# A change to a kernel

A Trainium2 kernel in raw Bass. Each change is traced through the code before it is run; then its result is given, and at the end why.

## The inputs

From the reference program:

~~~python
kernel_name = 'mk_hybrid_d1_jaxref_r4_f16a58'
~~~

The reference program's inputs, by name, type and shape:

~~~text
L0_attn_a_x: float32 [1, 2048, 512]
L0_attn_a_Wq: float32 [384, 512]
L0_attn_a_Wk: float32 [384, 512]
L0_attn_a_Wv: float32 [768, 512]
L0_attn_a_Wa: float32 [6, 512]
L0_attn_a_Wb: float32 [6, 512]
L0_attn_a_A_log: float32 [6]
L0_attn_a_dt_bias: float32 [6]
L0_attn_a_conv_q_w: float32 [384, 1, 4]
L0_attn_a_conv_k_w: float32 [384, 1, 4]
L0_attn_a_conv_v_w: float32 [768, 1, 4]
L0_attn_a_Wg: float32 [768, 512]
L0_attn_a_norm_w: float32 [128]
L0_attn_a_Wo: float32 [512, 768]
L0_attn_b_nu_log: float32 [64]
L0_attn_b_theta_log: float32 [64]
L0_attn_b_B_re: float32 [64, 512]
L0_attn_b_B_im: float32 [64, 512]
L0_attn_b_C_re: float32 [512, 64]
L0_attn_b_C_im: float32 [512, 64]
L0_attn_b_D: float32 [512]
L0_ffn_gate_w: float32 [32, 512]
L0_ffn_gate_bias: float32 [32]
L0_ffn_w1: float32 [32, 512, 256]
L0_ffn_w2: float32 [32, 256, 512]
L0_ffn_w3: float32 [32, 512, 256]
L0_ffn_shared_gate: float32 [512, 512]
L0_ffn_shared_up: float32 [512, 512]
L0_ffn_shared_down: float32 [512, 512]
~~~

## The kernel

This version passes the check below. Parts that the changes do not touch are left out, as marked.

~~~python
from contextlib import ExitStack
import numpy as np
import concourse.bass as bass
from concourse import mybir
F32 = mybir.dt.float32
BF16 = mybir.dt.bfloat16
U32 = mybir.dt.uint32
ALU = mybir.AluOpType
ACT = mybir.ActivationFunctionType
AX = mybir.AxisListType
T = 2048
D = 512
NT = 16
H = 6
DK = 64
E = 32
# ... lines 17 to 20 left out
C_ID, C_TRI, C_STRI = 0, 128, 256
C_BONE = 384
C_IOTA = C_BONE + 2
C_SGN = C_IOTA + 128
C_U = C_SGN + 2
C_L = C_U + 16
C_TOK = C_L + 16
C_N = C_TOK + 16
BK, RG, NP = 32, 4, 96
NW, NBF, NOB, NXN = 5, 4, 3, 4
# ... lines 31 to 37 stand in the diff
    c = np.zeros((128, C_N), np.float32)
    r = np.arange(128)
    s, t = r[:, None], r[None, :]
    c[:, C_ID:C_ID + 128] = s == t
    c[:, C_TRI:C_TRI + 128] = s <= t
    c[:, C_STRI:C_STRI + 128] = s < t
    c[:64, C_BONE] = 1
    c[64:, C_BONE + 1] = 1
    c[:, C_IOTA:C_IOTA + 128] = np.arange(128)
    c[:, C_TOK:C_TOK + 16] = s + 128 * np.arange(16) - 2 * T
# ... lines 48 to 60 left out
class Steps:
    def __init__(self, sem, names, by=1):
        self.sem, self.names, self.by, self.n = sem, names.split(), by, 0
    def at(self, name, i):
        return self.sem, self.by * (i * len(self.names) + self.names.index(name) + 1) if i >= 0 else 0
    def did(self, name, i):
        self.n += self.by
        assert (self.sem, self.n) == self.at(name, i), (name, i)
        return self.sem, self.by
# ... lines 70 to 73 left out
        self.engine, self.seen = engine, {}
    def wait_ge(self, sem, value):
        if value > self.seen.get(sem, 0):
            self.engine.wait_ge(sem, value)
            self.seen[sem] = value
def program(nc, a, out):
    ctx = ExitStack()
    with ctx:
# ... lines 82 to 85 left out
        def steps(name, what, by=1):
            return Steps(sem(name), what, by)
        def sb(name, shape, dt=F32, c=ctx):
            return c.enter_context(nc.sbuf_tensor(name, shape, dt))
        PS = ctx.enter_context(nc.psum_tensor("PS", [128, 8, 512], F32))
        X = sb("X", [128, NT, D])
        CON = sb("CON", [128, C_N])
        ones = sb("ones", [128, 128])
        ident = CON[:, C_ID:C_ID + 128]
        triu = CON[:, C_TRI:C_TRI + 128]
        stri = CON[:, C_STRI:C_STRI + 128]
# ... lines 97 to 102 left out
        c2 = sb("c2", [128, 4])
# ... lines 104 to 152 left out
        gs = sb("gs", [128, H, 128], c=att)
# ... lines 154 to 174 left out
        V_XN = steps("v_xn", "st0 st1 ag0 ag1 var xn0 xn1 za b1 b2 nb sp g")
# ... lines 176 to 200 left out
        V_OUT = steps("v_out", "X S o0 o1 o2 o3 s0 m0 s1 m1 qs ss ms0 ms1 ms2 n0 n1 x st ag")
# ... lines 202 to 205 left out
        V_TAB = steps("v_tab", "sp m1 m2 m3 c4 t1 t2 t3 t4 t5 t6 u")
        V_ROT = steps("v_rot", "a w0 w1 b w2 w3 c w4 w5")
        A_ROT = steps("a_rot", "s1 s0")
        W13 = sb("W13", [128, NW, 4, 512])
        sth = sb("sth", [128, 2, 512])
        smap = sb("smap", [128, 2 * E])
# ... lines 212 to 216 left out
        sc = sb("sc", [128, NT, E])
# ... lines 218 to 221 left out
        W2 = sb("W2", [128, NW, 2, 512])
        shT = sb("shT", [128, 4, 512])
        wslot = smap[:, E:2 * E]
        ring = W13[:, :, :, :].rearrange("p s k n -> p (s k n)")
        xr = ring[:, 0:2 * T].rearrange("p (s k n) -> p s k n", s=2, k=4)
        Ct, St = ring[:, 2 * T:3 * T], ring[:, 3 * T:4 * T]
        xl = ring[:, 4 * T:5 * T].rearrange("p (s n) -> p s n", s=4)
        ring2 = W2[:, :, :, :].rearrange("p s k n -> p (s k n)")
        BW = ring2[:, 0:1024].rearrange("p (j k n) -> p j k n", j=2, k=4)
# ... lines 231 to 237 stand in the diff
        cm2 = sb("cm2", [128, 4, 4, 4], c=gat)
        cnt = sb("cnt", [128, 4, 4], c=gat)
        v8 = sb("v8", [128, 4, 8], c=gat)
        i8 = sb("i8", [128, 4, 8], U32, c=gat)
        i8f = sb("i8f", [128, 4, 8], c=gat)
        ws = sb("ws", [128, 4], c=gat)
        msk = sb("msk", [128, 4, E], c=gat)
        cum = sb("cum", [128, 5, E], c=gat)
        tmp = sb("gtmp", [128, 4, 4, E], c=gat)
        pk = sb("pk", [128, 4, 4], c=gat)
        wk = sb("wk", [128, 4, 4], c=gat)
        onepos = sb("onepos", [128, 2, 4, 128], c=gat)
        oe = sb("oe", [128, 2, 4, 2 * E], c=gat)
        gat.close()
        exp = ExitStack()
        Bf = sb("Bf", [128, NBF, D], c=exp)
        BT = sb("BT", [128, 2, 4, 128], c=exp)
        eth = sb("eth", [128, 2, 256], c=exp)
        hT = sb("hT", [128, 2, 2, 128], c=exp)
        OB = sb("OB", [128, NOB, D], c=exp)
        exp.close()
        pad1 = sb("pad1", [128, PAD1])
        XN = sb("XN", [128, NXN, D])
        XNT = sb("XNT", [128, 4, 1536])
        SW = sb("SW", [128, 2, 4, D])
# ... lines 263 to 277 left out
        d_xi = [sem(f"d_xi{n}") for n in range(4)]
        d_bw, d_ct, d_dd, d_rot = (sem(n) for n in ("d_bw", "d_ct", "d_dd", "d_rot"))
        V_NV = steps("v_nv", "var")
        G_NV = steps("g_nv", "rstd")
        V_NX = steps("v_nx", "xn")
        P_NX = steps("p_nx", "xt")
        A_NX = steps("a_nx", "xt")
        P_LG = steps("p_lg", "lg")
        P_SH = steps("p_sh", "h0 h1 h2 h3 d0 d1 d2 d3")
# ... lines 287 to 293 stand in the diff
        P_TU, P_HI, P_DN = steps("p_tu", "t"), steps("p_hi", "h"), steps("p_dn", "d")
        A_BT, A_TH, A_OB = steps("a_bt", "bt"), steps("a_th", "th"), steps("a_ob", "ob")
        V_EX = steps("v_ex", "g h")
        V_LI = steps("v_li", "c0 c1 d")
        V_FR = steps("v_fr", "st ag")
        V_FN = steps("v_fn", "re nm")
        A_FS, A_FX, A_FT = steps("a_fs", "sd"), steps("a_fx", "xl"), steps("a_ft", "xt")
        P_FR = steps("p_fr", "xt")
        P_BK = steps("p_bk", "u0 u1 y0 y1 y2 y3")
# ... lines 303 to 327 left out
        def idle(*_):
# ... lines 329 to 345 left out
        def sp_attention(e, w):
            e.dma_start(CON[:, :], a["consts"]).then_inc(d_con, 16)
# ... lines 348 to 360 left out
            last = f"a{BK - 2}"
            for ch in range(NT):
# ... lines 363 to 367 left out
                w.wait_ge(*G_SOL.at(last, ch - 1))
                e.dma_start(nn[0:NP, :, :].rearrange("p s t -> p (s t)"), nbd.rearrange("k h s t -> (k h) (s t)").unsqueeze(0).to_broadcast([RG, 24, BK * BK])).then_inc(*d_nn.did("in", ch))
                w.wait_ge(*d_uw.at("out", ch - 1))
                e.dma_start(uu[0:NP, :, :], a["unit"].rearrange("p (i t) -> p i t", t=BK)).then_inc(*d_ui.did("in", ch))
                w.wait_ge(*G_SOL.at(last, ch))
# ... lines 373 to 379 left out
        def pe_attention(e, w):
# ... lines 381 to 400 left out
            def proj(B, half, b):
# ... lines 402 to 431 left out
                if half == 1 and b == 9:
                    w.wait_ge(*A_NRM.at("sq", B))
                    w.wait_ge(*bank7[0])
                    for j in range(6):
                        for cl in range(2):
                            o0 = cl * 12 + (j // 3) * 6 + j % 3
                            ins = e.matmul(PS[:, 7, o0:o0 + 4:3], sq[:, j, cl * 128:cl * 128 + 128], CON[:, C_BONE:C_BONE + 2], start=True, stop=True)
# ... lines 439 to 506 left out
            def outp(ch, b):
# ... lines 508 to 541 left out
                if b in (3, 5):
# ... lines 543 to 545 left out
                    w.wait_ge(*(V_OUT.at("o2", ch) if gr else bank2[0]))
# ... lines 547 to 558 left out
                if b == 11:
                    w.wait_ge(*V_OUT.at("s1", ch))
# ... lines 561 to 565 left out
                if 12 <= b < 15:
# ... lines 567 to 571 left out
                    for h in (2 * (b - 12), 2 * (b - 12) + 1):
                        if h == 3:
                            w.wait_ge(*A_OUT.at("oT1", ch))
                        ins = e.matmul(PS[:, 5, :], gs[:, h, :], WO[:, h, :], start=h == 0, stop=h == 5)
                    if b == 14:
                        ins.then_inc(*P_OUT.did("wo", ch))
            def tail(s, b):
# ... lines 579 to 586 left out
                if s >= 18 and b == 9:
# ... lines 588 to 594 left out
                    ins.then_inc(*P_LG.did("lg", r))
                    bank2[0] = A_GT.at("sc", r)
            beats((xn, proj, prep, solve, outp, tail))
        def act_attention(e, w):
# ... lines 599 to 678 left out
            def outp(ch, b):
# ... lines 680 to 690 left out
                if b in (4, 6):
# ... lines 692 to 694 left out
                    e.activation(grp(gs, gr), PS[:, 2 + 3 * gr, 0:384], ACT.Tanh, scale=0.5).then_inc(*A_OUT.did(f"g{gr}", ch))
                if b == 8:
                    w.wait_ge(*V_OUT.at("m1", ch))
                    e.activation(gs[:, :, :], o[:, :, :], ACT.Square).then_inc(*A_OUT.did("sq", ch))
                if b == 11:
                    w.wait_ge(*V_OUT.at("ss", ch))
                    for gr in range(2):
                        w.wait_ge(*P_OUT.at(f"oT{gr}", ch))
                        e.activation(grp(gs, gr), PS[:, 5 + gr, 0:384], ACT.Copy).then_inc(*A_OUT.did(f"oT{gr}", ch))
            def tables(s, b):
                def col(j):
                    return LS[:, j:j + 1]
                if s == CONST_SLOT and b == 9:
                    w.wait_ge(d_ls, 16)
                    e.activation(c2[:, 2:3], col(1), ACT.Exp).then_inc(*A_TAB.did("th", 0))
                    e.activation(c2[:, 0:1], col(0), ACT.Abs).then_inc(*A_TAB.did("e1", 0))
                    w.wait_ge(*A_TAB.at("e1", 0))
                    e.activation(c2[:, 0:1], c2[:, 0:1], ACT.Exp, scale=-1.0).then_inc(*A_TAB.did("e2", 0))
                    w.wait_ge(*A_TAB.at("e2", 0))
                    e.activation(c2[:, 1:2], c2[:, 0:1], ACT.Ln, bias=1.0).then_inc(*A_TAB.did("ln", 0))
                if s == CONST_SLOT and b == 13:
                    w.wait_ge(*V_TAB.at("sp", 0))
                    e.activation(c2[:, 1:2], c2[:, 1:2], ACT.Exp).then_inc(*A_TAB.did("x1", 0))
                    w.wait_ge(*A_TAB.at("x1", 0))
                    e.activation(col(2), c2[:, 1:2], ACT.Exp, scale=-1.0).then_inc(*A_TAB.did("x2", 0))
                if s == CONST_SLOT + 1 and b == 1:
                    w.wait_ge(*V_TAB.at("m3", 0))
# ... lines 722 to 738 left out
            def tail(s, b):
# ... lines 740 to 756 left out
                if s >= 18 and b == 10:
                    r = s - 18
                    w.wait_ge(*P_OUT.at("wo", 11))
                    w.wait_ge(*P_LG.at("lg", r))
                    e.activation(sc[:, 4 * r:4 * r + 4, :], PS[:, 2, 0:128].rearrange("p (i n) -> p i n", n=E), ACT.Exp, scale=-1.0).then_inc(*A_GT.did("sc", r))
            beats((xn, proj, prep, solve, outp, tail))
        def dve_attention(e, w):
            w.wait_ge(d_con, 16)
            e.tensor_copy(unitb[:, :], ident).then_inc(*V_INI.did("unit", 0))
            def xn(B, b):
                tt = two(B)
                if b == 0:
# ... lines 769 to 775 left out
                    e.tensor_scalar(rstd[:, tt], bmv[:, tt, 1], 1e-5, None, ALU.add).then_inc(*V_XN.did("var", B))
# ... lines 777 to 782 left out
                if b == 13:
# ... lines 784 to 787 left out
                    e.tensor_tensor(z2, ab[:, :, 0:H], SM[:, 0:H].unsqueeze(1).to_broadcast([128, 2, H]), ALU.add).then_inc(*V_XN.did("za", B))
                if b == 14:
# ... lines 790 to 800 left out
                    e.scalar_tensor_tensor(g[:, tt, :], sp[:, tt, :], -1.0, ea[:, :].unsqueeze(1).to_broadcast([128, 2, H]), ALU.mult, ALU.mult).then_inc(*V_XN.did("g", B))
# ... lines 802 to 855 left out
            def prep(ch, b):
# ... lines 857 to 863 left out
                if b == 2:
# ... lines 865 to 868 left out
                    e.tensor_tensor(kh[:, :, :, :], PS[:, 3, 0:384].rearrange("p (j g d) -> p j g d", d=DK, g=2),
                                    rn[:, ch, 6:12].rearrange("p (g j) -> p j g", g=2).unsqueeze(3).to_broadcast([128, 3, 2, DK]), ALU.mult).then_inc(*V_PREP.did("kh", ch))
# ... lines 871 to 889 left out
            def solve(ch, b):
# ... lines 891 to 894 left out
                for gr in range(2):
                    pb = PS[:, gr, 0:384]
                    hs = slice(3 * gr, 3 * gr + 3)
                    if b == 11:
                        w.wait_ge(*P_SOL.at(f"k{gr}", ch))
                        e.tensor_tensor(KT[:, hs, :], ident.unsqueeze(1).to_broadcast([128, 3, 128]), pb.rearrange("p (h n) -> p h n", n=128), ALU.add).then_inc(*V_SOL.did(f"K{gr}", ch))
# ... lines 901 to 909 left out
            def outp(ch, b):
# ... lines 911 to 920 left out
                if b == 2:
# ... lines 922 to 931 left out
                    for gr in range(2):
                        e.tensor_tensor(o[:, 3 * gr:3 * gr + 3, :], PS[:, 5 + gr, 0:384].rearrange("p (h n) -> p h n", n=128),
                                        eG[:, ch, 3 * gr:3 * gr + 3].unsqueeze(2).to_broadcast([128, 3, 128]), ALU.mult).then_inc(*V_OUT.did(f"o{gr}", ch))
# ... lines 935 to 939 left out
                if b in (5, 7):
# ... lines 941 to 943 left out
                    e.scalar_tensor_tensor(grp(gs, gr), grp(gs, gr), 1.0, pg, ALU.add, ALU.mult).then_inc(*V_OUT.did(f"s{gr}", ch))
                    w.wait_ge(*V_OUT.at(f"s{gr}", ch))
                    w.wait_ge(*V_OUT.at(f"o{2 + gr}", ch))
                    e.tensor_tensor(grp(o, gr), grp(o, gr), grp(gs, gr), ALU.mult).then_inc(*V_OUT.did(f"m{gr}", ch))
# ... lines 948 to 951 left out
                if b == 9:
                    w.wait_ge(*A_OUT.at("sq", ch))
                    w.wait_ge(*V_OUT.at("n1", ch - 1))
                    e.tensor_reduce(ms[:, :], gs[:, :, :], AX.X, ALU.add).then_inc(*V_OUT.did("ss", ch))
# ... lines 956 to 961 left out
                if b == 10:
                    w.wait_ge(*G_OUT.at("ms", ch))
                    for gr in range(2):
                        e.tensor_tensor(o[:, 3 * gr:3 * gr + 3, :], o[:, 3 * gr:3 * gr + 3, :], ms[:, 3 * gr:3 * gr + 3].unsqueeze(2).to_broadcast([128, 3, 128]), ALU.mult).then_inc(*V_OUT.did(f"n{gr}", ch))
# ... lines 966 to 973 left out
            def tables(s, b):
                def col(j):
                    return LS[:, j:j + 1]
                if s == CONST_SLOT and b == 11:
                    w.wait_ge(*A_TAB.at("ln", 0))
                    e.scalar_tensor_tensor(c2[:, 1:2], col(0), 0.0, c2[:, 1:2], ALU.max, ALU.add).then_inc(*V_TAB.did("sp", 0))
                if s == CONST_SLOT and b == 15:
                    w.wait_ge(*A_TAB.at("x2", 0))
                    e.tensor_tensor(col(3), col(2), col(2), ALU.mult).then_inc(*V_TAB.did("m1", 0))
                    w.wait_ge(*V_TAB.at("m1", 0))
                    e.tensor_scalar(col(3), col(3), -1.0, 1.0, ALU.mult, ALU.add).then_inc(*V_TAB.did("m2", 0))
                    w.wait_ge(*V_TAB.at("m2", 0))
                    e.tensor_scalar(col(3), col(3), 0.0, None, ALU.max).then_inc(*V_TAB.did("m3", 0))
                if s == CONST_SLOT + 1 and b == 3:
                    w.wait_ge(*A_TAB.at("sq", 0))
                    e.tensor_tensor(col(4), col(3), CON[:, C_SGN:C_SGN + 1], ALU.mult).then_inc(*V_TAB.did("c4", 0))
                    e.tensor_scalar(c2[:, 2:3], c2[:, 2:3], 0.15915494309189535, None, ALU.mult).then_inc(*V_TAB.did("t1", 0))
                    w.wait_ge(*V_TAB.at("t1", 0))
                    e.tensor_scalar(c2[:, 3:4], c2[:, 2:3], MAGIC, -MAGIC, ALU.add, ALU.add).then_inc(*V_TAB.did("t2", 0))
                    w.wait_ge(*V_TAB.at("t2", 0))
                    e.tensor_tensor(c2[:, 2:3], c2[:, 2:3], c2[:, 3:4], ALU.subtract).then_inc(*V_TAB.did("t3", 0))
                    w.wait_ge(*V_TAB.at("t3", 0))
                    e.tensor_scalar(c2[:, 3:4], c2[:, 2:3], 4096.0, None, ALU.mult).then_inc(*V_TAB.did("t4", 0))
                    w.wait_ge(*V_TAB.at("t4", 0))
                    e.tensor_scalar(c2[:, 3:4], c2[:, 3:4], MAGIC, -MAGIC, ALU.add, ALU.add).then_inc(*V_TAB.did("t5", 0))
                    w.wait_ge(*V_TAB.at("t5", 0))
                    e.tensor_scalar(col(5), c2[:, 3:4], 1.0 / 4096, None, ALU.mult).then_inc(*V_TAB.did("t6", 0))
                    w.wait_ge(*V_TAB.at("t6", 0))
                    e.tensor_tensor(col(6), c2[:, 2:3], col(5), ALU.subtract).then_inc(*V_TAB.did("u", 0))
# ... lines 1003 to 1025 left out
                if part == (1, 13):
                    w.wait_ge(*A_ROT.at("s1", n))
# ... lines 1028 to 1031 left out
            def tail(s, b):
                tables(s, b)
                if (s, b) in ((17, 5), (20, 0)):
# ... lines 1035 to 1037 left out
                    e.tensor_scalar(rstd[:, ii], bmv[:, ii, 1], 1e-5, None, ALU.add).then_inc(*V_NV.did("var", n))
# ... lines 1039 to 1046 left out
        def pool_attention(e, w):
            e.memset(pw[:, :], -0.5).then_inc(*G_INI.did("pw", 0))
            def xn(B, b):
                if b == 0:
                    w.wait_ge(*G_INI.at("pw", 0))
                    w.wait_ge(*V_XN.at("var", B))
# ... lines 1053 to 1077 left out
            def prep(ch, b):
                if b == 4:
# ... lines 1080 to 1082 left out
                    e.tensor_tensor(kd[:, ch % 2, :, :, :], kh[:, :, :, :], dG[:, ch, :].rearrange("p (g j) -> p j g", g=2).unsqueeze(3).to_broadcast([128, 3, 2, DK]), ALU.mult).then_inc(*G_PREP.did("kd", ch))
# ... lines 1084 to 1090 left out
            def substitute(ch, i):
                for s in range((BK - 1) * i // 10, (BK - 1) * (i + 1) // 10):
# ... lines 1093 to 1099 left out
                    e.tensor_tensor(t, uu[0:NP, 0:r, s:s + 1].to_broadcast([NP, r, c]), nn[0:NP, s:s + 1, s + 1:BK].to_broadcast([NP, r, c]), ALU.mult).then_inc(*G_SOL.did(f"m{s}", ch))
# ... lines 1101 to 1108 left out
                    e.tensor_tensor(ms[:, :], ms[:, :], pw[:, 0:6], ALU.pow).then_inc(*G_OUT.did("pow", ch))
# ... lines 1110 to 1112 left out
            def tail(s, b):
                if (s, b) in ((17, 5), (20, 0)):
                    n = s // 20
                    ii = (slice(0, 12), slice(12, 15))[n]
                    w.wait_ge(*V_NV.at("var", n))
                    e.tensor_tensor(rstd[:, ii], rstd[:, ii], pw[:, ii], ALU.pow).then_inc(*G_NV.did("rstd", n))
            beats((xn, proj, prep, solve, outp, tail))
        def attention_done(w):
            w.wait_ge(*P_OUT.at("wo", NT - 1))
            w.wait_ge(*V_OUT.at("ag", NT - 1))
            w.wait_ge(*A_OUT.at("oT1", NT - 1))
# ... lines 1124 to 1138 stand in the diff
                        if s < 4 and b % 3 == 0:
                            front(4 * s + b // 3)
                        if b == 7:
                            var(m, s - 1)
                        if b >= 8:
                            norm(m, 4 * (s - 1) + b - 8)
                    if s > 0 and b == 0:
                        shared(r - 1, 12)
# ... lines 1147 to 1157 stand in the diff
                if x + 2 < E:
                    turn(m, x + 2)
                if 0 <= x + 1 < E:
                    hidden(m, x + 1)
                if x >= 0:
                    down(m, x)
        def experts_done(w, m):
            w.wait_ge(*A_OB.at("ob", m * E + E - 1))
            w.wait_ge(*P_DN.at("d", m * E + E - 1))
# ... lines 1167 to 1172 left out
        def sp_mixture(e, w, m):
# ... lines 1174 to 1178 left out
                e.dma_start(W2[:, s, :, :], w2v[x]).then_inc(*d_w2[s].did("in", y // NW))
            def norm(m, i):
                if i < NT:
                    q = NT * m + i
                    w.wait_ge(*V_NX.at("xn", q))
                    e.dma_start(xnd[i * 128:i * 128 + 128, :], XN[:, q % NXN, :]).then_inc(*d_xn[q % NXN].did("out", q // NXN))
            def shared(r, b):
                if r not in LATE:
                    for tl in ((0, 1) if b == 11 else (2, 3) if b == 12 else ()):
# ... lines 1188 to 1194 stand in the diff
                        load(m * E + x)
            def down(m, x):
                if x + NW < E:
                    w.wait_ge(*P_DN.at("d", m * E + x))
                    load(m * E + x + NW)
            if m == 0:
                attention_done(w)
                e.dma_start(GB[:, :], a["gb"]).then_inc(d_gb, 16)
                for r in LATE:
                    for i in range(4 * r, 4 * r + 4):
                        base(0, i)
            else:
                w.wait_ge(*P_TU.at("t", E - 1))
                w.wait_ge(*P_HI.at("h", E - 1))
                w.wait_ge(*P_DN.at("d", E - 1))
                for j in range(2):
                    e.dma_start(BW[:, j, :, :], a[("bt", "btsw")[j]].rearrange("(c p) n -> p c n", p=128)).then_inc(d_bw, 16)
                for j in range(2):
                    e.dma_start(CWt[:, j, :], a[("ct", "ctsw")[j]]).then_inc(d_ct, 16)
                e.dma_start(DD[:, :], a["dvec"]).then_inc(d_dd, 16)
                for j in range(2):
                    w.wait_ge(*d_tb[j].at("out", 3))
                    e.dma_start((Ct, St)[j], tabs[j]).then_inc(d_rot, 16)
# ... lines 1218 to 1224 stand in the diff
            def norm(m, i):
                if i < NT:
                    q = NT * m + i
                    w.wait_ge(*V_NX.at("xn", q))
                    w.wait_ge(*bank0[0])
                    for k in range(4):
                        ins = e.transpose(cols(PS[:, 0, :], k), cols(XN[:, q % NXN, :], k), ident)
                    ins.then_inc(*P_NX.did("xt", q))
                    bank0[0] = A_NX.at("xt", q)
            def shared(r, b):
# ... lines 1235 to 1252 left out
                    if j == 1:
                        ins.then_inc(*P_SH.did(f"h{f}", r))
                for tl, fs in {8: ((0, (0, 1, 2)),), 9: ((1, (0, 1, 2)),), 10: ((0, (3,)), (1, (3,)), (2, (0, 1, 2, 3))), 11: ((3, (0, 1, 2, 3)),)}.get(b, ()):
                    w.wait_ge(d_sw[2], 16)
                    w.wait_ge(*V_SH.at(f"h{2 + tl // 2}", r))
                    for f in fs:
                        w.wait_ge(*V_SH.at(f"h{f}", r))
                        ins = e.matmul(PS[:, 4 + tl, :], shT[:, f, tl * 128:tl * 128 + 128], SD[:, f, :], start=f == 0, stop=f == 3)
                    if fs[-1] == 3:
# ... lines 1262 to 1286 stand in the diff
            def front(i):
                w.wait_ge(*A_FX.at("xl", i))
                w.wait_ge(*bank0[0])
                for k in range(4):
                    ins = e.transpose(cols(PS[:, 0, :], k), cols(xl[:, i % 4, :], k), ident)
                ins.then_inc(*P_FR.did("xt", i))
                bank0[0] = A_FT.at("xt", i)
            def back(n, b):
                u = n % 2
                if b < 2:
                    w.wait_ge(d_bw, 32)
# ... lines 1298 to 1327 left out
            def hidden(m, x):
# ... lines 1329 to 1332 left out
                w.wait_ge(*V_MAP.at("map", m))
                w.wait_ge(*V_EX.at("h", y - 2))
                for f in range(4):
                    for k in range(4):
                        ins = e.matmul(PS[:, bank, f * 128:f * 128 + 128], W13[:, y % NW, k, f * 128:f * 128 + 128], BT[:, x % 2, k, :], start=k == 0, stop=k == 3)
                ins.then_inc(*P_HI.did("h", y))
            def down(m, x):
                y = m * E + x
                w.wait_ge(*V_EX.at("h", y))
                w.wait_ge(*d_w2[y % NW].at("in", y // NW))
                w.wait_ge(*A_OB.at("ob", y - 2))
                w.wait_ge(*V_SH.at("x3", 7 if m else LATE[0] - 1))
# ... lines 1345 to 1351 stand in the diff
                if i < NT:
                    w.wait_ge(*P_NX.at("xt", NT * m + i))
                    w.wait_ge(*P_SH.at("h3", i // 4 if m else -1))
                    w.wait_ge(*P_LG.at("lg", 4 * m - 1))
                    e.activation(xntc(i * 128, i * 128 + 128), PS[:, 0, :].rearrange("p (k n) -> p k n", k=4), ACT.Copy).then_inc(*A_NX.did("xt", NT * m + i))
            def shared(r, b):
                if b < 8 and b % 2 == 1:
                    f = b // 2
                    w.wait_ge(*P_SH.at(f"h{f}", r))
                    w.wait_ge(*(V_SH.at(f"h{f - 2}", r) if f > 1 else V_SH.at(f"h{f + 2}", r - 1)))
# ... lines 1362 to 1368 stand in the diff
            def front(i):
                def sd(i):
                    w.wait_ge(*V_FR.at("ag", i))
                    w.wait_ge(*G_INI.at("eps", 0))
                    e.activation(rstd[:, i:i + 1], bmv[:, i, 1:2], ACT.Sqrt, bias=eps[:, :]).then_inc(*A_FS.did("sd", i))
                if i == 0:
                    experts_done(w, 0)
                    sd(0)
                if i + 1 < NT:
# ... lines 1378 to 1389 left out
            def hidden(m, x):
                y = m * E + x
                w.wait_ge(*P_HI.at("h", y))
                w.wait_ge(*V_EX.at("h", y - 2))
                e.activation(eth[:, x % 2, :], PS[:, 2 + x % 2, 0:256], ACT.Tanh, scale=0.5).then_inc(*A_TH.did("th", y))
            def down(m, x):
                y = m * E + x
                w.wait_ge(*P_DN.at("d", y))
                w.wait_ge(*d_acc.at("out", y - NOB))
# ... lines 1399 to 1405 stand in the diff
                return LS[:, j:j + 1]
            def var(m, n):
                ii = slice(4 * n, 4 * n + 4) if m else slice(NT - 1, NT)
                w.wait_ge(*(V_BK.at("a3", n) if m else V_OUT.at("ag", NT - 1)))
                w.wait_ge(*A_FX.at("xl", 4 * n + 3 if m else -1))
                e.tensor_scalar(rstd[:, ii], bmv[:, ii, 1], 1e-5, None, ALU.add).then_inc(*V_NV.did("var", 3 + n if m else 2))
            def norm(m, i):
                if i < NT:
                    q = NT * m + i
# ... lines 1415 to 1418 left out
            def shared(r, b):
# ... lines 1420 to 1426 left out
                    e.tensor_tensor(shT[:, f, :], s, pu, ALU.mult).then_inc(*V_SH.did(f"h{f}", r))
                for tl in ((0, 1) if b == 11 else (2, 3) if b == 12 else ()):
                    i = 4 * (r % 4) + tl
                    w.wait_ge(*P_SH.at(f"d{tl}", r))
                    w.wait_ge(*V_NX.at("xn", 4 * r + tl))
                    if r in LATE:
                        w.wait_ge(d_xi[r], 16)
                    e.scalar_tensor_tensor(X[:, i, :], PS[:, 4 + tl, :], 0.5, X[:, i, :], ALU.mult, ALU.add).then_inc(*V_SH.did(f"x{tl}", r))
            def gate(r, p):
# ... lines 1436 to 1443 stand in the diff
                scn = sc[:, 4 * n:4 * n + 4, :]
                sbg = sbi[:, :, :].rearrange("p i (g n) -> p i g n", g=4)
                gi = gsum[:, :, :].unsqueeze(3).to_broadcast([128, 4, 4, 4])
# ... lines 1447 to 1453 stand in the diff
                    after("s1")
                    e.reciprocal(scn, scn).then_inc(*V_GT.did("sc", r))
                    after("sc")
                    e.tensor_tensor(sbi[:, :, :], scn, GB[:, :].unsqueeze(1).to_broadcast([128, 4, E]), ALU.add).then_inc(*V_GT.did("sb", r))
                    after("sb")
                    for i in range(4):
# ... lines 1460 to 1466 stand in the diff
                    e.tensor_tensor(cmp[:, :, :, :], gi, gj, ALU.is_ge).then_inc(*V_GT.did("ge", r))
                    e.tensor_tensor(cm2[:, :, :, :], gi, gj, ALU.is_gt).then_inc(*V_GT.did("gt", r))
                    after("ge")
                    e.tensor_tensor(cmp[:, :, :, :], cmp[:, :, :, :], cu, ALU.mult).then_inc(*V_GT.did("gu", r))
                    after("gt")
                    e.tensor_tensor(cm2[:, :, :, :], cm2[:, :, :, :], cl, ALU.mult).then_inc(*V_GT.did("gl", r))
                    after("gl")
                    e.tensor_tensor(cmp[:, :, :, :], cmp[:, :, :, :], cm2[:, :, :, :], ALU.add).then_inc(*V_GT.did("gc", r))
                    after("gc")
                    e.tensor_reduce(cnt[:, :, :], cmp[:, :, :, :], AX.X, ALU.add).then_inc(*V_GT.did("cr", r))
                    after("cr")
# ... lines 1478 to 1484 stand in the diff
                    ins.then_inc(*V_GT.did("v8", r))
                    after("v8")
                    for i in range(4):
                        ins = e.max_index(i8[:, i, :], v8[:, i, :], sbi[:, i, :])
                    ins.then_inc(*V_GT.did("i8", r))
                    after("i8")
# ... lines 1491 to 1500 stand in the diff
                    after("m1")
                    e.tensor_tensor(msk[:, :, :], msk[:, :, :], oh[:, 2, :, :], ALU.add).then_inc(*V_GT.did("m2", r))
                    after("m2")
                    e.tensor_tensor(msk[:, :, :], msk[:, :, :], oh[:, 3, :, :], ALU.add).then_inc(*V_GT.did("mk", r))
                    if n == 0:
                        e.memset(cum[:, 0, :], 0.0).then_inc(*V_GT.did("c0", r))
                    else:
                        after("c4", r - 1)
                        e.tensor_copy(cum[:, 0, :], cum[:, 4, :]).then_inc(*V_GT.did("c0", r))
# ... lines 1510 to 1522 stand in the diff
                    e.tensor_reduce(wk[:, :, :], tmp[:, :, :, :], AX.X, ALU.add).then_inc(*V_GT.did("w", r))
                    after("w")
                    e.tensor_reduce(ws[:, :], wk[:, :, :].rearrange("p k i -> p i k"), AX.X, ALU.add).then_inc(*V_GT.did("ws", r))
                    after("ws")
                    e.tensor_scalar(ws[:, :], ws[:, :], 1e-20, None, ALU.add).then_inc(*V_GT.did("we", r))
                    after("we")
# ... lines 1529 to 1551 stand in the diff
                    if i // 4 in LATE:
                        w.wait_ge(*V_SH.at(f"x{i % 4}", i // 4))
                    w.wait_ge(*V_NX.at("xn", NT - 1))
                    e.bn_stats(bst[:, i, :], X[:, i, :]).then_inc(*V_FR.did("st", i))
                    w.wait_ge(*V_FR.at("st", i))
                    e.bn_aggr(bmv[:, i, :], bst[:, i, :]).then_inc(*V_FR.did("ag", i))
                if i == 0:
                    experts_done(w, 0)
                    w.wait_ge(d_ct, 32)
                    e.tensor_scalar(CWt[:, 0, :], CWt[:, 0, :], CON[:, C_SGN:C_SGN + 1], None, ALU.mult).then_inc(*V_LI.did("c0", 0))
                    e.tensor_scalar(CWt[:, 1, :], CWt[:, 1, :], -1.0, None, ALU.mult).then_inc(*V_LI.did("c1", 0))
# ... lines 1563 to 1573 left out
            def back(n, b):
# ... lines 1575 to 1581 left out
                if b == 2:
# ... lines 1583 to 1589 left out
                    e.tensor_tensor_scan(gst[:, u, :], col(2).to_broadcast([128, 512]), rr[:, :], init, ALU.mult, ALU.add).then_inc(*V_BK.did("g", n))
# ... lines 1591 to 1600 left out
                    e.bn_stats(bst[:, i, :], X[:, i, :]).then_inc(*V_BK.did(f"s{j}", n))
                    w.wait_ge(*V_BK.at(f"s{j}", n))
                    e.bn_aggr(bmv[:, i, :], bst[:, i, :]).then_inc(*V_BK.did(f"a{j}", n))
            def hidden(m, x):
                y = m * E + x
                s, bank = eth[:, x % 2, :], 2 + x % 2
                w.wait_ge(*A_TH.at("th", y))
                e.scalar_tensor_tensor(s, s, 1.0, PS[:, bank, 0:256], ALU.add, ALU.mult).then_inc(*V_EX.did("g", y))
                w.wait_ge(*V_EX.at("g", y))
                w.wait_ge(*P_DN.at("d", y - 2))
# ... lines 1611 to 1617 stand in the diff
                ii = slice(4 * n, 4 * n + 4) if m else slice(NT - 1, NT)
                w.wait_ge(*V_NV.at("var", 3 + n if m else 2))
                e.tensor_tensor(rstd[:, ii], rstd[:, ii], pw[:, ii], ALU.pow).then_inc(*G_NV.did("rstd", 3 + n if m else 2))
            def back(n, b):
                if b == 2:
# ... lines 1623 to 1628 stand in the diff
                e.indirect_dma_start(
                    out=Bf[:, y % NBF, :], out_offset=None, in_=xnd, in_offset=bass.IndirectOffsetOnAxis(ap=slot[:, x:x + 1], axis=0),
                    bounds_check=T - 1, oob_is_err=False).then_inc(*d_bf[y % NBF].did("in", y // NBF))
            def turn(m, x):
                if x == 0:
                    w.wait_ge(*V_MAP.at("map", m))
                    e.memset(Bf[:, :, :], 0.0).then_inc(*G_BF.did("zero", m))
                    w.wait_ge(*G_BF.at("zero", m))
                    for s in range(NXN):
# ... lines 1638 to 1640 left out
                if x + NBF < E:
                    gather(m, x + NBF)
            def down(m, x):
                y = m * E + x
                w.wait_ge(*A_OB.at("ob", y))
                w.wait_ge(*d_base.at("out", NT * m + NT - 1))
                w.wait_ge(*d_acc.at("out", y - 1))
                e.indirect_dma_start(
                    out=ymix[m], out_offset=bass.IndirectOffsetOnAxis(ap=slot[:, x:x + 1], axis=0), in_=OB[:, y % NOB, :], in_offset=None,
# ... lines 1650 to 1656 stand in the diff
        def _(e):
            w = Queue(e)
            act_attention(e, w)
            for m in range(2):
                act_mixture(e, w, m)
        @block.sync
        def _(e):
            w = Queue(e)
            sp_attention(e, w)
# ... lines 1666 to 1687 left out
def layout(i):
# ... lines 1689 to 1698 left out
    br, bi, cr, ci = (f("attn_b_" + n).T for n in ("B_re", "B_im", "C_re", "C_im"))
    lsm = _np.stack([cat([f("attn_b_nu_log")] * 2), cat([f("attn_b_theta_log")] * 2)], 1)
    d = {
# ... lines 1702 to 1705 left out
        "bt": cat([br, bi], 1), "btsw": cat([bi, br], 1), "ct": cat([cr, ci]), "ctsw": cat([ci, cr]),
# ... lines 1707 to 1725 left out
~~~

## The check

Each version is built for the chip and then run in the instruction-level simulator with its race detector on. The run must end, and the outputs must be finite and agree with the reference within bounds. A version can fail by a data race, a semaphore race, a deadlock, NaN or inf, wrong values, a read of memory that it has not written, or a refusal by the build. The simulator fills memory that was never written with NaN and refuses most reads of bytes that still belong to an earlier tile.

## Change 1, to the kernel above

~~~diff
--- before.py
+++ after.py
@@ -31,7 +31,7 @@
 BEATS = 16
 CONST_SLOT, ROT_SLOTS = 3, (5, 8, 11, 14)
 PAD0, PAD1 = 104, 6912
-GATE = 13
+GATE_STEPS = dict(ld=0, lg=0, sc=0.2, p1=0.4, p2=0.7, p3=1, p4=1.5, pos=3, p6=3.5, p7=4, o0=4.2, o1=4.7, o2=5.2, o3=5.7, m0=5.5, m1=6, m2=6.5, m3=7, add=7.4, map=7.5)
 LATE = (2, 3)
 TURNS = {(17 + n // 4, (8 + 2 * n) if n < 4 else 1 + 2 * (n % 4)): n for n in range(NT - 1)}
 def shape_constants():
@@ -231,7 +231,7 @@
         CWt, bu, gst, pr = (ring2[:, 1024 * i:1024 * i + 1024].rearrange("p (j n) -> p j n", j=2) for i in range(1, 5))
         gat = ExitStack()
         sbi = sb("sbias", [128, 4, E], c=gat)
-        oh = sb("oh", [128, 4, 4, E], c=gat)
+        oh2 = sb("oh", [128, 2, 4, 4, E], c=gat)
         m8 = sb("m8", [128, 4, 4, 8], c=gat)
         gsum = sb("gsum", [128, 4, 4], c=gat)
         cmp = sb("cmp", [128, 4, 4, 4], c=gat)
@@ -287,7 +287,8 @@
         A_SH = steps("a_sh", "t0 t1 t2 t3")
         V_SH = steps("v_sh", "g0 h0 g1 h1 g2 h2 g3 h3 x0 x1 x2 x3")
         A_GT = steps("a_gt", "sc")
-        V_GT = steps("v_gt", "s1 sc sb m8 gs ge gt gu gl gc cr cn sm v8 i8 if oh m1 m2 mk c0 c1 c2 c3 c4 p q u w ws we wr wk o0 o1 o2 o3 add")
+        V_GT = steps("v_gt", "s1 sc sb m8 gs ge gt gu gl gc cr cn sm v8 i8 if oh m1 m2 mk c0 c1 c2 c3 c4 p q u w ws we wr wk")
+        V_GA, G_GT = steps("v_ga", "add"), steps("g_gt", "o0 o1 o2 o3")
         V_MAP = steps("v_map", "map")
         P_GT = steps("p_gt", "pos m0 m1 m2 m3")
         G_BF = steps("g_bf", "zero")
@@ -1124,15 +1125,21 @@
             w.wait_ge(*G_OUT.at("ms", NT - 1))
             for j in range(2):
                 w.wait_ge(*d_tb[j].at("out", 3))
-        def mixture_beats(m, var, norm, shared, gate, front, back):
+        def gate_beat(m, n, step):
+            t = GATE_STEPS[step]
+            if m == 0:
+                if n == 3 and step in ("lg", "sc"):
+                    return 3 + t
+                return (0, 5.25, 10, 14.75)[n] + t + (0.5 if n == 0 and t >= 3 else 0)
+            return 12 * (n + 2) + (t if n == 3 else 1.5 * t)
+        def mixture_beats(m, var, norm, shared, gate, front, back, mine="", last=2):
+            events = sorted((gate_beat(m, n, step), n, step) for n in range(4) for step in mine.split() if step != "map" or n == 3)
             if m == 0:
                 var(m, 3)
-            pieces = 4 * GATE
-            done = 0
             for s in range(2) if m == 0 else range(6):
                 r = s + 2 * m
                 for b in range(12):
-                    if m == 0 and s == 0 and b == 2:
+                    if m == 0 and s == 0 and b == last:
                         norm(m, NT - 1)
                     if m == 1 and 1 <= s < 5:
                         back(s - 1, b)
@@ -1147,11 +1154,9 @@
                     shared(r, b)
                     if m == 1 and s == 0 and b >= 8:
                         front(b - 8)
-                    due = min(pieces, pieces * (12 * s + b + 1) // 22) if m == 0 else max(0, GATE * (12 * (s - 2) + b + 1) // 12)
-                    while done < due:
-                        gate(4 * m + done // GATE, done % GATE)
-                        done += 1
-            gate(4 * m + 4, 0)
+                    while events and events[0][0] < 12 * s + b + 1:
+                        t, n, step = events.pop(0)
+                        gate(4 * m + n, step)
             shared(r, 12)
         def expert_beats(m, turn, hidden, down):
             for x in range(-2, E):
@@ -1188,7 +1193,7 @@
                         w.wait_ge(*V_SH.at(f"x{tl}", r))
                         base(r // 4, 4 * (r % 4) + tl)
             def gate(r, p):
-                if r == 4 * m + (2 if m == 0 else 3) and p == 0:
+                if r == 4 * m + (2 if m == 0 else 3):
                     if m == 1:
                         recurrence_done(w)
                     for x in range(NW):
@@ -1218,7 +1223,7 @@
                 experts_done(w, 0)
                 for n in range(4):
                     e.dma_start(X[:, 4 * n:4 * n + 4, :], yd[512 * n:512 * n + 512, :].rearrange("(i p) n -> p i n", p=128)).then_inc(d_xi[n], 16)
-            mixture_beats(m, idle, norm, shared, gate, idle, idle)
+            mixture_beats(m, idle, norm, shared, gate, idle, idle, "ld")
             expert_beats(m, idle, idle, down)
         def pe_mixture(e, w, m):
             bank0 = [A_BT.at("bt", m * E - 2)]
@@ -1262,25 +1267,24 @@
                         ins.then_inc(*P_SH.did(f"d{tl}", r))
             def gate(r, p):
                 n = r - 4 * m
-                if n == 4:
-                    return
-                if p == 0 and r > 2:
+                if p == "lg" and r > 2:
                     w.wait_ge(*A_NX.at("xt", 4 * r + 3))
-                    w.wait_ge(*V_GT.at("add", r - 1))
+                    w.wait_ge(*(A_GT.at("sc", 2) if r == 3 else V_GA.at("add", r - 1)))
                     if r == 4:
                         w.wait_ge(*V_EX.at("h", E - 2))
                     for i in range(4 * n, 4 * n + 4):
                         for k in range(4):
                             ins = e.matmul(PS[:, 2, i % 4 * E:i % 4 * E + E], xntc(i * 128, i * 128 + 128)[:, k, :], GW[:, k, :], start=k == 0, stop=k == 3)
                     ins.then_inc(*P_LG.did("lg", r))
-                if p == 5:
+                if p == "pos":
                     w.wait_ge(*V_GT.at("c3", r))
-                    w.wait_ge(*A_GT.at("sc", max(r, 2)))
+                    w.wait_ge(*V_GA.at("add", r - 1))
+                    w.wait_ge(*A_GT.at("sc", max(r, 3)))
                     e.matmul(PS[:, 2, 256:384], stri, msk[:, :, :].rearrange("p i n -> p (i n)"), start=True, stop=False)
                     e.matmul(PS[:, 2, 256:384], ones[:, :], cum[:, 0:4, :].rearrange("p i n -> p (i n)"), start=False, stop=True).then_inc(*P_GT.did("pos", r))
-                if 8 <= p < 12:
-                    i = p - 8
-                    w.wait_ge(*V_GT.at(f"o{i}", r))
+                if p in ("m0", "m1", "m2", "m3"):
+                    i = int(p[1])
+                    w.wait_ge(*G_GT.at(f"o{i}", r))
                     for k in range(4):
                         ins = e.matmul(PS[:, 2, 384:384 + 2 * E], onepos[:, i % 2, k, :], oe[:, i % 2, k, :], start=i == 0 and k == 0, stop=i == 3 and k == 3)
                     ins.then_inc(*P_GT.did(f"m{i}", r))
@@ -1345,7 +1349,7 @@
                 for k in range(2):
                     ins = e.matmul(PS[:, 4 + x % 2, :], hT[:, x % 2, k, :], W2[:, y % NW, k, :], start=k == 0, stop=k == 1)
                 ins.then_inc(*P_DN.did("d", y))
-            mixture_beats(m, idle, norm, shared, gate, front, back)
+            mixture_beats(m, idle, norm, shared, gate, front, back, "lg pos m0 m1 m2 m3")
             expert_beats(m, turn, hidden, down)
         def act_mixture(e, w, m):
             def norm(m, i):
@@ -1362,7 +1366,7 @@
                     e.activation(sth[:, f % 2, :], PS[:, 4 + 2 * (f % 2), :], ACT.Tanh, scale=0.5).then_inc(*A_SH.did(f"t{f}", r))
             def gate(r, p):
                 n = r - 4 * m
-                if n < 4 and p == 0 and r > 2:
+                if r > 2:
                     w.wait_ge(*P_LG.at("lg", r))
                     w.wait_ge(*V_GT.at("u", r - 4))
                     e.activation(sc[:, 4 * n:4 * n + 4, :], PS[:, 2, 0:128].rearrange("p (i n) -> p i n", n=E), ACT.Exp, scale=-1.0).then_inc(*A_GT.did("sc", r))
@@ -1399,7 +1403,7 @@
                 e.activation(OB[:, y % NOB, :], PS[:, 4 + x % 2, :], ACT.Copy, scale=wslot[:, x:x + 1]).then_inc(*A_OB.did("ob", y))
             if m == 0:
                 attention_done(w)
-            mixture_beats(m, idle, norm, shared, gate, front, idle)
+            mixture_beats(m, idle, norm, shared, gate, front, idle, "sc")
             expert_beats(m, turn, hidden, down)
         def dve_mixture(e, w, m):
             def col(j):
@@ -1436,8 +1440,9 @@
                 def after(name, r=r):
                     w.wait_ge(*V_GT.at(name, r))
                 n = r - 4 * m
-                if n == 4:
-                    after("add", r - 1)
+                oh = oh2[:, r % 2, :, :, :]
+                if p == "map":
+                    w.wait_ge(*V_GA.at("add", r))
                     w.wait_ge(*d_acc.at("out", m * E - 1))
                     e.tensor_scalar(slot[:, :], smap[:, 0:E], float(2 * T), None, ALU.add).then_inc(*V_MAP.did("map", m))
                     return
@@ -1447,7 +1452,7 @@
                 gj = gsum[:, :, :].unsqueeze(2).to_broadcast([128, 4, 4, 4])
                 cu = CON[:, C_U:C_U + 16].rearrange("p (i j) -> p i j", j=4).unsqueeze(1).to_broadcast([128, 4, 4, 4])
                 cl = CON[:, C_L:C_L + 16].rearrange("p (i j) -> p i j", j=4).unsqueeze(1).to_broadcast([128, 4, 4, 4])
-                if p == 1:
+                if p == "p1":
                     w.wait_ge(*A_GT.at("sc", r))
                     w.wait_ge(d_gb, 16)
                     e.tensor_scalar(scn, scn, 1.0, None, ALU.add).then_inc(*V_GT.did("s1", r))
@@ -1460,7 +1465,7 @@
                         for k in range(4):
                             ins = e.max(m8[:, i, k, :], sbi[:, i, k * 8:k * 8 + 8])
                     ins.then_inc(*V_GT.did("m8", r))
-                if p == 2:
+                if p == "p2":
                     after("m8")
                     e.tensor_tensor(gsum[:, :, :], m8[:, :, :, 0], m8[:, :, :, 1], ALU.add).then_inc(*V_GT.did("gs", r))
                     after("gs")
@@ -1478,7 +1483,7 @@
                     e.tensor_scalar(cnt[:, :, :], cnt[:, :, :], 2.0, None, ALU.is_ge).then_inc(*V_GT.did("cn", r))
                     after("cn")
                     e.tensor_tensor(sbg, sbg, cnt[:, :, :].unsqueeze(3).to_broadcast([128, 4, 4, 8]), ALU.mult).then_inc(*V_GT.did("sm", r))
-                if p == 3:
+                if p == "p3":
                     after("sm")
                     for i in range(4):
                         ins = e.max(v8[:, i, :], sbi[:, i, :])
@@ -1491,10 +1496,11 @@
                     e.tensor_copy(i8f[:, :, :], i8[:, :, :]).then_inc(*V_GT.did("if", r))
                     after("if")
                     io = CON[:, C_IOTA:C_IOTA + 32].unsqueeze(1).to_broadcast([128, 4, E])
+                    w.wait_ge(*G_GT.at("o3", r - 2))
                     for k in range(4):
                         ins = e.tensor_tensor(oh[:, k, :, :], io, i8f[:, :, k:k + 1].to_broadcast([128, 4, E]), ALU.is_equal)
                     ins.then_inc(*V_GT.did("oh", r))
-                if p == 4:
+                if p == "p4":
                     after("oh")
                     w.wait_ge(*P_GT.at("pos", r - 1))
                     e.tensor_tensor(msk[:, :, :], oh[:, 0, :, :], oh[:, 1, :, :], ALU.add).then_inc(*V_GT.did("m1", r))
@@ -1510,13 +1516,13 @@
                     for i in range(4):
                         after(f"c{i}")
                         e.tensor_tensor(cum[:, i + 1, :], cum[:, i, :], msk[:, i, :], ALU.add).then_inc(*V_GT.did(f"c{i + 1}", r))
-                if p == 6:
+                if p == "p6":
                     pos = PS[:, 2, 256:384].rearrange("p (i n) -> p i n", n=E).unsqueeze(1).to_broadcast([128, 4, 4, E])
                     w.wait_ge(*P_GT.at("pos", r))
                     e.tensor_tensor(tmp[:, :, :, :], oh[:, :, :, :], pos, ALU.mult).then_inc(*V_GT.did("p", r))
                     after("p")
                     e.tensor_reduce(pk[:, :, :], tmp[:, :, :, :], AX.X, ALU.add).then_inc(*V_GT.did("q", r))
-                if p == 7:
+                if p == "p7":
                     after("q")
                     e.tensor_tensor(tmp[:, :, :, :], oh[:, :, :, :], scn.unsqueeze(1).to_broadcast([128, 4, 4, E]), ALU.mult).then_inc(*V_GT.did("u", r))
                     after("u")
@@ -1529,23 +1535,14 @@
                     e.reciprocal(ws[:, :], ws[:, :]).then_inc(*V_GT.did("wr", r))
                     after("wr")
                     e.tensor_tensor(wk[:, :, :], wk[:, :, :], ws[:, :].unsqueeze(1).to_broadcast([128, 4, 4]), ALU.mult).then_inc(*V_GT.did("wk", r))
-                if p == 12:
+                if p == "add":
                     w.wait_ge(*P_GT.at("m3", r))
                     if n == 0:
                         w.wait_ge(*A_OB.at("ob", m * E - 1))
-                        e.tensor_copy(smap[:, :], PS[:, 2, 384:384 + 2 * E]).then_inc(*V_GT.did("add", r))
+                        e.tensor_copy(smap[:, :], PS[:, 2, 384:384 + 2 * E]).then_inc(*V_GA.did("add", r))
                     else:
-                        after("add", r - 1)
-                        e.tensor_tensor(smap[:, :], smap[:, :], PS[:, 2, 384:384 + 2 * E], ALU.add).then_inc(*V_GT.did("add", r))
-                if 8 <= p < 12:
-                    i = p - 8
-                    u, c = i % 2, C_TOK + 4 * n + i
-                    after("wk")
-                    w.wait_ge(*(P_GT.at(f"m{i - 2}", r) if i > 1 else P_GT.at(f"m{i + 2}", r - 1)))
-                    e.tensor_tensor(onepos[:, u, :, :], CON[:, C_IOTA:C_IOTA + 128].unsqueeze(1).to_broadcast([128, 4, 128]),
-                                    pk[:, :, i].unsqueeze(2).to_broadcast([128, 4, 128]), ALU.is_equal)
-                    e.tensor_scalar(oe[:, u, :, 0:E], oh[:, :, i, :], CON[:, c:c + 1], None, ALU.mult)
-                    e.tensor_tensor(oe[:, u, :, E:2 * E], oh[:, :, i, :], wk[:, :, i].unsqueeze(2).to_broadcast([128, 4, E]), ALU.mult).then_inc(*V_GT.did(f"o{i}", r))
+                        w.wait_ge(*V_GA.at("add", r - 1))
+                        e.tensor_tensor(smap[:, :], smap[:, :], PS[:, 2, 384:384 + 2 * E], ALU.add).then_inc(*V_GA.did("add", r))
             def front(i):
                 def moments(i):
                     w.wait_ge(d_xi[i // 4], 16)
@@ -1611,7 +1608,7 @@
                 e.tensor_tensor(hT[:, x % 2, :, :].rearrange("p k n -> p (k n)"), s, PS[:, bank, 256:512], ALU.mult).then_inc(*V_EX.did("h", y))
             if m == 0:
                 attention_done(w)
-            mixture_beats(m, var, norm, shared, gate, front, back)
+            mixture_beats(m, var, norm, shared, gate, front, back, "p1 p2 p3 p4 p6 p7 add map", 0)
             expert_beats(m, idle, hidden, idle)
         def pool_mixture(e, w, m):
             def var(m, n):
@@ -1623,6 +1620,16 @@
                     w.wait_ge(*V_BK.at("g", n))
                     w.wait_ge(*P_BK.at("y3", n - 1))
                     e.tensor_tensor(pr[:, 1, :], gst[:, n % 2, :], St[:, n * 512:n * 512 + 512], ALU.mult).then_inc(*G_BK.did("p", n))
+            def gate(r, p):
+                i, n = int(p[1]), r - 4 * m
+                u, c = i % 2, C_TOK + 4 * n + i
+                oh = oh2[:, r % 2, :, :, :]
+                w.wait_ge(*V_GT.at("wk", r))
+                w.wait_ge(*(P_GT.at(f"m{i - 2}", r) if i > 1 else P_GT.at(f"m{i + 2}", r - 1)))
+                e.tensor_tensor(onepos[:, u, :, :], CON[:, C_IOTA:C_IOTA + 128].unsqueeze(1).to_broadcast([128, 4, 128]),
+                                pk[:, :, i].unsqueeze(2).to_broadcast([128, 4, 128]), ALU.is_equal)
+                e.tensor_tensor(oe[:, u, :, 0:E], oh[:, :, i, :], CON[:, c:c + 1].unsqueeze(1).to_broadcast([128, 4, E]), ALU.mult)
+                e.tensor_tensor(oe[:, u, :, E:2 * E], oh[:, :, i, :], wk[:, :, i].unsqueeze(2).to_broadcast([128, 4, E]), ALU.mult).then_inc(*G_GT.did(f"o{i}", r))
             def gather(m, x):
                 y = m * E + x
                 w.wait_ge(*P_TU.at("t", y - NBF))
@@ -1650,7 +1657,7 @@
                     bounds_check=T - 1, oob_is_err=False, compute_op=ALU.add).then_inc(*d_acc.did("out", y))
             if m == 0:
                 attention_done(w)
-            mixture_beats(m, var, idle, idle, idle, idle, back)
+            mixture_beats(m, var, idle, idle, gate, idle, back, "o0 o1 o2 o3")
             expert_beats(m, turn, idle, down)
         block = ctx.enter_context(nc.Block())
         @block.scalar
~~~

### Trace

1. The hunks in order.
- `GATE` becomes `GATE_STEPS`, a table of named steps with times.
- `oh` becomes `oh2` [128,2,4,4,E], 4096 B per partition instead of 2048.
- `V_GT` loses `o0..o3 add`. `V_GA` ("add") and `G_GT` ("o0 o1 o2 o3") are new.
- `gate_beat` and `mixture_beats` schedule by time; `mine` and `last` are new parameters.
- SP runs `ld`. PE runs lg, pos, m0..m3, with lg 3 early under a new wait. ACT runs `sc`.
- DVE keeps p1..p7, add and map, uses `oh2[:, r % 2]`, and runs norm 15 at beat 0.
- Pool gains the one-hot builder `gate`, which writes `onepos` and `oe`.

2. Space and overlay. In floats, `gat` is 128+1024+128+16+64+64+16+32+32+32+4+128+160+512+16+16+1024+512 = 3908. `exp` holds 2048+1024+512+512+1536 = 5632, and `pad1` is 6912 from the same base, so nothing after it moves. `oe` now lies at about 3396..3908, over the end of `eth` and the start of `hT` (3584..4096), where it did not reach before. For m=0, `hT` is first written after PE `hidden`, which waits `V_MAP map`; map waits `V_GA add 3`, which waits `P_GT m3 3`, the last reader of `oe`. For m=1, Pool waits `V_GT wk 4`. DVE issues that after `front(0)`, whose `experts_done(w, 0)` waits `P_DN d 31`, the last reader of `hT`. Both directions hold.

3. Do the `did` asserts hold in the new order? m=0, DVE:
- n=0: p1 0.4, p2 0.7, p3 1, p4 1.5, p6 4.0, p7 4.5, add 7.9.
- n=1: p1 5.65, p4 6.75, p6 8.75, p7 9.25, add 12.65.
- n=2: p1 10.4, p7 14, add 17.4.
- n=3: p1 15.15, p7 18.75, add 22.15, map 22.25.

`V_GT` now ends at wk, and each p7 precedes the next p1 (4.5<5.65, 9.25<10.4, 14<15.15). `V_GA` is its own counter and rises in order. PE has pos 3.5, m 6..7.5; pos 8.25, m 10.75..12.25; pos 13, m 15.5..17; pos 17.75, m 20.25..21.75. `P_GT` keeps its order. Pool has o 4.7..6.2, 9.45..10.95 and so on, also in order. The last event, 22.25, is below 24. In m=1 the spacing is 12 with add at 11.1 after the start, and n=3 ends at 67.5, below 72. Every event is issued.

4. Lg 3 at t=3. It waits `A_NX xt 15`. ACT issues that at beat 2, from PE norm at beat 2, from DVE norm at beat 0, which needs Pool `rstd` from `var(m, 3)` ahead of the loop. Does bank 2 still have an attention reader? The wait is `A_GT sc 2`, and PE had waited `V_OUT s1` at beat 11 of each `outp`, after the s0 read on DVE's queue. `attention_done` in the PE part is not visible. The `XNTl` columns of blocks 12..15 are rewritten only by m=1 norm, which waits `P_LG lg 3`.

5. Bank 2 after that. pos 0 waits `A_GT sc max(r, 3)` = 3, so ACT has finished reading before PE writes. DVE p6 reads after pos. m0 waits `G_GT o0`, which waits wk, which follows q and p, so DVE's pos read is over. add reads after m3. pos r+1 waits `V_GA add r-1` in its own index, and lg 4..7 wait the same. The first expert write to bank 2 waits map. No two engines hold the bank together.

6. Written bits. A `start=True` clears the whole 2 KiB bank's bits on the 32-partition quadrants that its output touches, as the Trainium skill's PSUM page states. Can one fall between m0 and m3, which accumulate in columns 384..447? In PE's order lg 3 (t=3) and pos 0 (3.5) precede m0 0 (6.0), and pos 1 (8.25) follows m3 0 (7.5). The later groups have the same gaps, and in m=1 lg 5 at 36 follows m3 4 at 34.5. The sums stay whole.

7. Pool reads against DVE writes. `oh2[r%2]` is rewritten in p3 after `G_GT o3 r-2`. For r=1 it is the other half, so Pool's reads of r=0 are safe while p3/p4 of r=1 run. `pk` and `wk` are single: could p6/p7 of r=1 overwrite them under Pool's o3 of r=0? p6 waits `P_GT pos 1`, pos 1 waits `V_GA add 0`, add 0 waits m3 0, and m3 0 waits `G_GT o3 0`. Closed. The other half of `tmp` work is DVE alone.

8. `onepos` and `oe` slots: o_i waits m_{i-2}, or m_{i+2} of r-1 for i<2, the moved line unchanged. Only the third Pool instruction increments. A core starts the next instruction after finishing its own share, so the third's completion on all cores covers the first two. The three neither read nor overwrite each other's output.

9. Legality. All Pool operands are in SBUF, as the GPSIMD page requires. `CON[:, c:c+1].unsqueeze(1)` is [128,1,1] and broadcasts to [128,4,E]; `pk[:, :, i].unsqueeze(2)` broadcasts to [128,4,128]. `c = C_TOK + 4n + i` stays within 16 columns. Loading of `CON` reaches Pool through `V_GT wk`, since DVE waited `d_con`. The Trainium skill does not say that Pool refuses `is_equal`.

10. Deadlock by beats. lg 3, sc 3 and pos 0 fall in beat 3, p6 0 in 4, p7 0 in 4, o0 in 4, m0 in 6, m3 and add 0 in 7, pos 1 in 8. Gate is the last call in a beat on each engine, so same-beat waits such as p6 7 (63.5) on pos 7 (63) point at an instruction whose own waits lie earlier. Pool's `back` at beat 26 waits DVE's `V_BK g` of the same beat, ahead of o0 at 30.3. DVE waits Pool's gate only for r-2. No cycle appears.

11. SP. `ld` for n=2 at t=10 lands on beat 10, where the old piece 26 landed (52·11//22 = 26, so due 28 only at beat 11, while 26 done means p=0 of r=2 is next). That formula puts piece 26 at beat 11, one beat later than the new one. `load` still follows SP's `attention_done`, so the ring's attention users are finished. For m=1 it is beat 60 after `recurrence_done`. Other `ld` calls do nothing.

12. ACT sc r waits `V_GT u r-4`; for r=4 that is u 0. Name `add` survives in no printed `V_GT` use. Hidden lines might hold one, but none is shown.

13. Weighing: nothing found fails. The riskiest new access is Pool's read of single-buffered `pk`/`wk` beside DVE's next round, closed by `w.wait_ge(*V_GA.at("add", r - 1))` in pos. The residue is hidden lines and Pool's acceptance of the compare. The forecast is a pass.

Verdict before the run: it passes the check (chance of passing: 84 in 100).

### Result

The version was refused by the build.

~~~text
AssertionError: tensor_tensor on nc.gpsimd: is_equal with in0 dt.float32, in1 dt.float32 and out dt.float32 has no Pool-engine datapath: with a floating-point out the Pool engine runs only pow, or add, subtract and mult on floating-point inputs (neuron-cc: NCC_IBIR766 "the Pool engine only supports pow/add/subtract/mult for float TensorTensor", or NCC_IXCG966 / NCC_IXCG083 when in0 is a 32- or 64-bit integer); use nc.vector.tensor_tensor
  line 1694, in _: pool_mixture(e, w, m)
  line 1660, in pool_mixture: mixture_beats(m, var, idle, idle, gate, idle, back, "o0 o1 o2 o3")
  line 1159, in mixture_beats: gate(4 * m + n, step)
  line 1629, in gate: e.tensor_tensor(onepos[:, u, :, :], CON[:, C_IOTA:C_IOTA + 128].unsqueeze(1).to_broadcast([128, 4, 128]),
~~~

## Trying a fix

The message says that a Pool `tensor_tensor` with float inputs and a float output may run only pow, add, subtract and mult. The refused call is the first one in Pool's new `gate`: it compares the float32 iota in `CON` with the float32 `pk` by `ALU.is_equal` and writes float32 `onepos`. Change 1 moved that compare from DVE to Pool. Step 9 named the compare but did not settle it. The two `oe` products use `ALU.mult`, so they may stay on Pool; no other printed Pool compare exists. One repair is to build `onepos` on DVE, with its own counter that PE waits on beside `G_GT`, and with the `P_GT` wait that frees each slot. DVE would now also wait for `m0` and `m1`, so `o2` and `o3` need times after them, yet before `m2` and `m3`.

~~~diff
--- before.py
+++ after.py
@@ -32,5 +32,5 @@
 CONST_SLOT, ROT_SLOTS = 3, (5, 8, 11, 14)
 PAD0, PAD1 = 104, 6912
-GATE_STEPS = dict(ld=0, lg=0, sc=0.2, p1=0.4, p2=0.7, p3=1, p4=1.5, pos=3, p6=3.5, p7=4, o0=4.2, o1=4.7, o2=5.2, o3=5.7, m0=5.5, m1=6, m2=6.5, m3=7, add=7.4, map=7.5)
+GATE_STEPS = dict(ld=0, lg=0, sc=0.2, p1=0.4, p2=0.7, p3=1, p4=1.5, pos=3, p6=3.5, p7=4, o0=4.2, o1=4.7, o2=5.6, o3=6.1, m0=5.5, m1=6, m2=6.5, m3=7, add=7.4, map=7.5)
 LATE = (2, 3)
 TURNS = {(17 + n // 4, (8 + 2 * n) if n < 4 else 1 + 2 * (n % 4)): n for n in range(NT - 1)}
@@ -290,4 +290,5 @@
         V_GT = steps("v_gt", "s1 sc sb m8 gs ge gt gu gl gc cr cn sm v8 i8 if oh m1 m2 mk c0 c1 c2 c3 c4 p q u w ws we wr wk")
         V_GA, G_GT = steps("v_ga", "add"), steps("g_gt", "o0 o1 o2 o3")
+        V_ON = steps("v_on", "o0 o1 o2 o3")
         V_MAP = steps("v_map", "map")
         P_GT = steps("p_gt", "pos m0 m1 m2 m3")
@@ -1286,4 +1287,5 @@
                     i = int(p[1])
                     w.wait_ge(*G_GT.at(f"o{i}", r))
+                    w.wait_ge(*V_ON.at(f"o{i}", r))
                     for k in range(4):
                         ins = e.matmul(PS[:, 2, 384:384 + 2 * E], onepos[:, i % 2, k, :], oe[:, i % 2, k, :], start=i == 0 and k == 0, stop=i == 3 and k == 3)
@@ -1536,4 +1538,10 @@
                     after("wr")
                     e.tensor_tensor(wk[:, :, :], wk[:, :, :], ws[:, :].unsqueeze(1).to_broadcast([128, 4, 4]), ALU.mult).then_inc(*V_GT.did("wk", r))
+                if p in ("o0", "o1", "o2", "o3"):
+                    i = int(p[1])
+                    after("q")
+                    w.wait_ge(*(P_GT.at(f"m{i - 2}", r) if i > 1 else P_GT.at(f"m{i + 2}", r - 1)))
+                    e.tensor_tensor(onepos[:, i % 2, :, :], CON[:, C_IOTA:C_IOTA + 128].unsqueeze(1).to_broadcast([128, 4, 128]),
+                                    pk[:, :, i].unsqueeze(2).to_broadcast([128, 4, 128]), ALU.is_equal).then_inc(*V_ON.did(f"o{i}", r))
                 if p == "add":
                     w.wait_ge(*P_GT.at("m3", r))
@@ -1609,5 +1617,5 @@
             if m == 0:
                 attention_done(w)
-            mixture_beats(m, var, norm, shared, gate, front, back, "p1 p2 p3 p4 p6 p7 add map", 0)
+            mixture_beats(m, var, norm, shared, gate, front, back, "p1 p2 p3 p4 p6 p7 o0 o1 o2 o3 add map", 0)
             expert_beats(m, idle, hidden, idle)
         def pool_mixture(e, w, m):
@@ -1627,6 +1635,4 @@
                 w.wait_ge(*V_GT.at("wk", r))
                 w.wait_ge(*(P_GT.at(f"m{i - 2}", r) if i > 1 else P_GT.at(f"m{i + 2}", r - 1)))
-                e.tensor_tensor(onepos[:, u, :, :], CON[:, C_IOTA:C_IOTA + 128].unsqueeze(1).to_broadcast([128, 4, 128]),
-                                pk[:, :, i].unsqueeze(2).to_broadcast([128, 4, 128]), ALU.is_equal)
                 e.tensor_tensor(oe[:, u, :, 0:E], oh[:, :, i, :], CON[:, c:c + 1].unsqueeze(1).to_broadcast([128, 4, E]), ALU.mult)
                 e.tensor_tensor(oe[:, u, :, E:2 * E], oh[:, :, i, :], wk[:, :, i].unsqueeze(2).to_broadcast([128, 4, E]), ALU.mult).then_inc(*G_GT.did(f"o{i}", r))
~~~

Pool keeps only float products, and DVE runs the compare it ran before. PE waits for both halves of each step. Every new wait points to an earlier gate time: `m0` 5.5, `o2` 5.6, `m2` 6.5, and likewise `m1`, `o3`, `m3`, also when scaled or shifted. `pk` is rewritten only after `m3`. No tile grows. One semaphore is added. Left are hidden lines, the Pool broadcast of one `CON` column, and a race in the other moves that the build error hid. Chance of passing: 80 in 100.

The patched version passed the check.

The pass confirms the build's rule and, in the simulator, the order around `onepos`; the patched version was not run on a chip. The patch cures the fault for the check. Pool keeps the `oe` products and gives up the compare.

## Why change 1 failed

The deciding rule comes from the message: on Pool, a `tensor_tensor` with a floating-point output may run pow, or add, subtract and mult on floating-point inputs, and a compare is outside that list. `sb` gives its tiles `dt=F32` by default, so the operands here fall under it. Before the change these lines were safe because `dve_mixture` issued the compare on the Vector engine.

On a chip. The build refuses this version, so no program exists and nothing reaches a chip.

The trace in hindsight. Step 9 went wrong. It checked memory, shapes and the index `c`, then passed over the operation because it knew of no stated refusal of `is_equal`. That takes the absence of a rule for permission, and step 13 kept it only as a residue.

The printed code gave a warning. The diff moves three instructions off DVE and rewrites one of them, `tensor_scalar(... CON[:, c:c + 1], None, ALU.mult)`, as a broadcast `tensor_tensor` with mult, while the compare is moved as it stood. The Pool `tensor_tensor` calls printed in the passing kernel use only `ALU.mult` and `ALU.pow`. A check of each moved opcode and dtype against the engine's float set would have found it.

The opening of step 11, that `ld` for n=2 lands on beat 10 "where the old piece 26 landed", is false: at beat 10 the old `due` is 26, which issues only pieces 0 to 25. Its later sentence, beat 11, is right, and the slip does not bear on the fault.

Recounted, the 3908 floats of step 2, the event times of step 3 and the bank 2 chain of steps 5 and 7 hold. The build stopped before the failing version's ordering was tested. The patched version passed with the same bank 2 chain, though with `o2` and `o3` later than step 3 lists and one more wait before each `m` matmul. No second fault showed.

To carry over. When a change moves a `tensor_tensor` from the Vector engine to Pool, check the ALU operation together with its input and output dtypes: with a float output, the message allows only pow, or add, subtract and mult on float inputs, so a compare such as `is_equal` is refused.
